# A change to a kernel

A Trainium2 kernel in Tile for eight cores. Each change is traced through the code before it is run; then its result is given, and at the end why.

## The inputs

From the reference program:

~~~python
kernel_name = 'mk_audio_tower_d1_tok_audfeat1024_r4_6f4d16'
~~~

The reference program's inputs, by name, type and shape, before any split over the cores:

~~~text
x: bfloat16 [8, 750, 256]
L0_tok_conv_w: bfloat16 [256, 256, 2]
L0_tok_conv_b: bfloat16 [256]
L0_tok_ln_gamma: bfloat16 [256]
L0_tok_ln_beta: bfloat16 [256]
L0_attn_Wq: bfloat16 [1024, 256]
L0_attn_Wk: bfloat16 [256, 256]
L0_attn_Wv: bfloat16 [256, 256]
L0_attn_Wo: bfloat16 [256, 1024]
L0_ffn_wg1: bfloat16 [256, 64]
L0_ffn_bg1: bfloat16 [64]
L0_ffn_wg2: bfloat16 [64, 8]
L0_ffn_w_in: bfloat16 [8, 256, 512]
L0_ffn_w_out: bfloat16 [8, 512, 256]
~~~

## The kernel

This version passes the check below. Lines that stand in the diff are not repeated here, as marked.

~~~python
import concourse.bass as bass
from concourse import mybir
F32 = mybir.dt.float32
BF16 = mybir.dt.bfloat16
F16 = mybir.dt.float16
ACT = mybir.ActivationFunctionType
ALU = mybir.AluOpType
AX = mybir.AxisListType
NT = 3
L = 750
S = 375
D = 256
# ... lines 13 to 18 stand in the diff
    nc = tc.nc
    pe, dve, act, pool, sp = nc.tensor, nc.vector, nc.scalar, nc.gpsimd, nc.sync
    out = outs[0]
    with (
# ... lines 23 to 34 stand in the diff
        warm = ct([128, 512], BF16, "warm")
        x_sb = ct([128, NT, 512], BF16, "x_sb")
        cw_sb = ct([128, 2, 512], BF16, "cw_sb")
        cb0 = ct([128, D], BF16, "cb0")
        on0 = ct([128, 128], BF16, "on0")
        nhalf = ct([128, 1], F32, "nhalf")
        econ = ct([128, NE], F32, "econ")
        dve.memset(idb[:], 0.0)
        dve.memset(cb0[:], 0.0)
        dve.memset(warm[:], 0.0)
        dve.memset(idl[:], 0.0)
        dve.memset(x_sb[:, 2, :], 0.0)
        dve.memset(on0[:], 1.0)
# ... lines 48 to 54 stand in the diff
        gam = ct([128, D], BF16, "gam")
        bet = ct([128, D], BF16, "bet")
        with tc.manual_schedule(engines={mybir.EngineType.Pool}):
            def eye(t, v):
                pool.affine_select(out=t[:], in_=t[:], compare_op=ALU.not_equal, fill=v, base=0,
                                   pattern=[[-1, 128]], channel_multiplier=1)
            eye(idb, 1.0)
            eye(idl, 0.5)
            pool.dma_start(out=gam[:], in_=ins["L0_tok_ln_gamma"][:].partition_broadcast(128))
            pool.dma_start(out=bet[:], in_=ins["L0_tok_ln_beta"][:].partition_broadcast(128))
            eye(idh, 1.0)
        xv = ins["x"].rearrange("a (t k) c -> (a t) (k c)", k=2)
        wq_sb = ct([128, 8, D], BF16, "wq_sb")
        wk_sb = ct([128, 2, D], BF16, "wk_sb")
        wv_sb = ct([128, 2, D], BF16, "wv_sb")
        wo_sb = ct([128, 2, 1024], BF16, "wo_sb")
        wg1 = ct([128, 2, 64], BF16, "wg1")
        bg1b = ct([64, 1], BF16, "bg1b")
        wg2b = ct([64, NE], BF16, "wg2b")
        win = ct([128, NE, 2, 512], BF16, "win")
        wout = ct([128, NE, 4, D], BF16, "wout")
        with tc.manual_schedule(engines={mybir.EngineType.SP}):
            sp.dma_start(out=x_sb[:, 0, :], in_=xv[0:128])
            act.dma_start(out=cw_sb[:], in_=ins["L0_tok_conv_w"].rearrange("(h p) i k -> p h (i k)", p=128))
            sp.dma_start(out=cb0[0:1, :], in_=ins["L0_tok_conv_b"].rearrange("(a c) -> a c", a=1))
            sp.dma_start(out=x_sb[:, 1, :], in_=xv[128:256])
            sp.dma_start(out=x_sb[0:LAST, 2, :], in_=xv[256:S])
            sp.dma_start(out=wq_sb[:], in_=ins["L0_attn_Wq"].rearrange("(m p) c -> p m c", p=128))
            sp.dma_start(out=wk_sb[:], in_=ins["L0_attn_Wk"].rearrange("(h p) c -> p h c", p=128))
            sp.dma_start(out=wv_sb[:], in_=ins["L0_attn_Wv"].rearrange("(h p) c -> p h c", p=128))
            sp.dma_start(out=wo_sb[:], in_=ins["L0_attn_Wo"].rearrange("(h p) c -> p h c", p=128))
            sp.dma_start(out=wg1[:], in_=ins["L0_ffn_wg1"].rearrange("(k p) g -> p k g", p=128))
            sp.dma_start(out=bg1b[:], in_=ins["L0_ffn_bg1"].rearrange("(g o) -> g o", o=1))
            sp.dma_start(out=wg2b[:], in_=ins["L0_ffn_wg2"][:, :])
            for e in range(0, NE, 2):
                for ee in range(2):
                    sp.dma_start(out=win[:, e + ee], in_=ins["L0_ffn_w_in"][e + ee].rearrange("(k p) f -> p k f", p=128))
                for ee in range(2):
                    sp.dma_start(out=wout[:, e + ee], in_=ins["L0_ffn_w_out"][e + ee].rearrange("(f p) d -> p f d", p=128))
# ... lines 94 to 100 stand in the diff
        cwT = ct([128, 4, D], BF16, "cwT")
        cwv = cw_sb[:].rearrange("p h (i k) -> p h k i", k=2)
        xT = ct([128, NT, 4, 128], BF16, "xT")
        h_sb = ct([128, NT, D], F32, "h_sb")
        xnT = ct([128, NT, 2, 128], BF16, "xnT")
        def xpose_x(i, copy):
            transposes([x_sb[:, i, j * 128:(j + 1) * 128] for j in range(4)], xT[:, i], copy)
        def stat_a(src, name):
            st = wk.tile([128, 6], F32, name=name + "st")
            dve.bn_stats(out=st[:], in_=src)
            mv = wk.tile([128, 2], F32, name=name + "mv")
            dve.bn_aggr(out=mv[:], in_=st[:])
            ve = wk.tile([128, 1], F32, name=name + "v")
            dve.tensor_scalar(out=ve[:], in0=mv[:, 1:2], scalar1=EPS, scalar2=None, op0=ALU.add)
            r = wk.tile([128, 1], F32, name=name + "r")
            pool.tensor_tensor(out=r[:], in0=ve[:], in1=nhalf[:], op=ALU.pow)
            return mv, r
        def stat_n(mv, r, name):
            nmr = wk.tile([128, 1], F32, name=name + "m")
# ... lines 120 to 126 stand in the diff
        def conv_main(i, ps):
# ... lines 128 to 136 stand in the diff
        pool.memset(V[:, :, :, 64:65], 1.0)
# ... lines 138 to 163 stand in the diff
                act.copy(out=wqT[:, kc, xx * 512:(xx + 1) * 512].rearrange("c (j u d) -> c u j d", u=2, j=4),
                         in_=pt[:, xx * 4:(xx + 1) * 4, :].rearrange("c m o -> c (m o)").rearrange("c (u j d) -> c u j d", u=2, j=4))
# ... lines 166 to 190 stand in the diff
            warmup(1)
# ... lines 192 to 392 stand in the diff
~~~

## The check

Each version is built for the chip and then run in the instruction-level simulator with its race detector on. The run must end, and the outputs must be finite and agree with the reference within bounds. A version can fail by a data race, a semaphore race, a deadlock, NaN or inf, wrong values, a read of memory that it has not written, or a refusal by the build. The simulator fills memory that was never written with NaN and refuses most reads of bytes that still belong to an earlier tile. Tile gives a tile its slot at its first write; tiles of one tag take their slots in the order in which the code first writes them, while other ready work may be reordered; a deadlock over slots is found when the kernel is built. The race detector takes semaphore waits and drains, with what follows from them, as order. Queue order serves between TensorE's matmuls and transposes, except in the row-tile case below; on another engine it does not order a compute instruction's write after an earlier compute instruction's read, whatever the distance. It also counts as data races, when nothing orders them, two engines on one PSUM bank and 32-partition quadrant, reads included; two matmuls from different row tiles of one tiling mode into one bank and quadrant; and two Pool instructions in which different Q7 cores both read or both write the same 16 partitions, the cores being counted from each operand's start partition. A wait on an engine's compute instruction covers its earlier compute instructions. Most reads of SBUF or PSUM bytes last written under another tensor's name are refused, padding included.

## Change 1, to the kernel above

~~~diff
--- before.py
+++ after.py
@@ -13,6 +13,21 @@
 NE = 8
 EPS = 1e-5
 LAST = S - 2 * 128
+ORDER = """
+bn1 zg2 ag1 bgc:A ep1 Qc0b hz2 S0:0 wo1:0 Vc0 th0:A pw1 bn2 S1:1 nm1 ag2 xn1:A ep2 mk0 th1:A xnT1:1 xnc1 pw2 A0.0 Q1a:0 woc1:A mk1 A0.1 nm2
+K1:0 A0.2 Q1b:1 xn2:A Kc1 A0.3 V1:1 A1.0 Qc1b:A xnT2:1 A0.4 Vc1:A S5:1 A1.1 xnc2 T0:0 A1.2 th5:A Qc1a K2:0 V2:1 A1.3 Kc2:A S2:0 A1.4 mk5
+Vc2:A Q2a:1 ex0:A A5.0 T1:1 th2:A A5.1 PV0:01 ex1:A N0.0 S3:0 mk2 N0.1 T5:0 Qc2a:A A2.0 PV1:01 ex5:A S8:1 N1.0 A2.1 th8:A N1.1 T2:1 th3:A
+mk8 S7:1 PV5:0 ex2:A A8.0 mk3 S4:0 N5.0 oT0:0 A8.1 th4:A A3.0 PV2:1 T8:1 oc0:A mk4 N2.0 S9:0 A3.1 th9:A A4.0 T3:0 th7:A mk9 S6:0 N2.1 A4.1
+ex3:A W0:1 mk7 A9.0 th6:A A7.0 Q2b:1 ex8:A mk6 h0.0 T4:0 A9.1 Qc2b:A PV8:1 A6.0 ex4:A T9:1 N8.0 S10:0 A6.1 S11:1 ex9:A N8.1 T6:0 h0.1 N5.1
+th10:A PV3:1 h0.2 A7.1 PV9:0 ex6:A h0.3 S13:0 mk10 N9.0 N3.0 N9.1 T7:1 N3.1 th13:A hp0 PV4:0 A10.0 PV6:1 ex7:A S12:0 y0 mk13 A10.1 yT0:0
+th12:A N4.0 yc0 T10:1 N6.0 N4.1 th11:A mk12 G0.0:0 N6.1 A13.0 ex10:A mk11 A12.0 PV7:0 ge0.0:A r0:1 A13.1 oT1:0 A11.0 G0.2:1 A12.1 A11.1
+T12:1 oc1 ge0.2:A G0.3:0 N7.0 N7.1 rg0:A T13:0 ge0.3:A rl0:0 PV10:1 l0.0 G0.1:1 l0.1 N10.0 l0.2 N10.1 lp0 H0.0:0 ge0.1:A W1:1 ex12:A g0.0
+g0.1 g0.2 g0.3 ac0.0 ex13:A h1.0 T11:1 h1.1 PV12:0 ex11:A PV13:1 h1.2 N12.0 h1.3 N13.0 N12.1 hp1 N13.1 PV11:0 y1 H0.1:1 N11.0 N11.1 yT1:0
+oT2:1 ac0.1 H0.2:0 oc2:A yc1 r1:1 G1.0:0 ac0.2 rg1:A G1.3:1 ge1.0:A rl1:0 W2:1 l1.0 l1.1 ge1.3:A l1.2 lp1 G1.1:0 h2.0 h2.1 H1.0:0 h2.2
+ge1.1:A h2.3 g1.0 hp2 g1.1 g1.2 G1.2:1 y2 g1.3 ac1.0 yT2:0 H1.1:1 ge1.2:A yc2 r2:0 G2.0:0 ac1.1 rg2:A rl2:0 G2.1:1 ge2.0:A l2.0 l2.1 l2.2
+lp2 H1.2:1 ge2.1:A H2.0:0 ac1.2 G2.2:0 g2.0 g2.1 g2.2 g2.3 ac2.0 H2.1:1 ge2.2:A G2.3:1 ac2.1 H2.2:0 ge2.3:A H1.3:1 ac2.2 ac1.3 H2.3:0 H0.3:1
+ac2.3 ac0.3
+""".split()
 def input_shard_spec():
     return {"x": (("core_a", "core_b", "hbm"), None, None)}
 def kernel(tc, ins, outs):
@@ -23,12 +38,18 @@
         tc.tile_pool(name="const", bufs=1) as const,
         tc.tile_pool(name="wk", bufs=3) as wk,
         tc.tile_pool(name="att", bufs=4) as att,
-        tc.tile_pool(name="psS", bufs=2, space=bass.MemoryType.PSUM) as psS,
-        tc.tile_pool(name="psT", bufs=2, space=bass.MemoryType.PSUM) as psT,
-        tc.tile_pool(name="psM", bufs=2, space=bass.MemoryType.PSUM) as psM,
+        tc.tile_pool(name="hold", bufs=6) as hold,
+        tc.tile_pool(name="ps", bufs=1, space=bass.MemoryType.PSUM) as psum,
     ):
         def ct(shape, dt, name):
             return const.tile(shape, dt, name=name)
+        turn = {"s": 0, "m": 0, "t": 0}
+        def bank(kind, slot=None, dt=None):
+            if slot is None:
+                slot = turn[kind]
+                turn[kind] = 1 - slot
+            shape, std = {"s": ([128, 2, 512], F32), "m": ([128, 512], F32), "t": ([128, 8, 128], BF16)}[kind]
+            return psum.tile(shape, dt or std, name="%s%d" % (kind, slot))
         idb = ct([128, 128], BF16, "idb")
         idl = ct([128, 128], BF16, "idl")
         idh = ct([128, 128], F16, "idh")
@@ -48,7 +69,7 @@
         dve.memset(nhalf[:], -0.5)
         dve.memset(idh[:], 0.0)
         dve.memset(econ[:], 2.718281828459045)
-        wps = psM.tile([128, 512], F32, name="m")
+        wps = bank("m")
         def warmup(n):
             for _ in range(n):
                 pe.matmul(wps[:], lhsT=warm[:, 0:128], rhs=warm[:], start=True, stop=True)
@@ -94,7 +115,7 @@
         bg1 = ct([64, 1], F32, "bg1")
         wg2 = ct([64, NE], F32, "wg2")
         def transposes(blocks, dst, copy, dt=BF16, ident=None):
-            pt = psT.tile([128, 8, 128], BF16, name="pt")
+            pt = bank("t")
             for k, b in enumerate(blocks):
                 pe.transpose(pt[:, k, :], b, idb[:])
             copy(out=dst, in_=pt[:, 0:len(blocks), :])
@@ -120,7 +141,7 @@
             dve.scalar_tensor_tensor(out=nmr[:], in0=mv[:, 0:1], scalar=-1.0, in1=r[:], op0=ALU.mult, op1=ALU.mult)
             return nmr
         def conv_pre(i):
-            ps = psM.tile([128, 512], F32, name="m")
+            ps = bank("m")
             for j in range(4):
                 pe.matmul(ps[:, (j % 2) * 128:(j % 2 + 1) * 128], lhsT=xT[:, i, j, :], rhs=idl[:], start=(j == 0), stop=False)
             return ps
@@ -128,9 +149,6 @@
             for j in range(4):
                 pe.matmul(ps[:, 0:D], lhsT=xT[:, i, j, :], rhs=cwT[:, j, :], start=False, stop=False)
             pe.matmul(ps[:, 0:D], lhsT=on0[:], rhs=cb0[:], start=False, stop=True)
-        def ln_apply(src, name, dst):
-            mv, r = stat_a(src, name)
-            dve.tensor_scalar(out=dst, in0=src, scalar1=mv[:, 0:1], scalar2=r[:], op0=ALU.subtract, op1=ALU.mult)
         QT = ct([128, NT, 8, 128], BF16, "QT")
         KT = ct([128, 2, NT, 128], BF16, "KT")
         V = ct([128, NT, 4, 65], BF16, "V")
@@ -138,26 +156,28 @@
         wqT = ct([128, 2, 1024], BF16, "wqT")
         wkvT = ct([128, 2, 512], BF16, "wkvT")
         woT = ct([128, 8, D], BF16, "woT")
-        def qkv(i, cq):
-            ps = psM.tile([128, 512], F32, name="m")
-            qs = psS.tile([128, 2, 512], F32, name="s")
-            qv = qs[:].rearrange("p x (j n) -> p x j n", j=4)
+        def qkv_k(i):
+            kp = bank("m")
             for xx in range(2):
                 for kc in range(2):
-                    pe.matmul(ps[:, xx * 128:(xx + 1) * 128], lhsT=wkvT[:, kc, xx * 128:(xx + 1) * 128], rhs=xnT[:, i, kc, :],
+                    pe.matmul(kp[:, xx * 128:(xx + 1) * 128], lhsT=wkvT[:, kc, xx * 128:(xx + 1) * 128], rhs=xnT[:, i, kc, :],
                               start=(kc == 0), stop=(kc == 1))
-            for m in range(8):
-                xx, j = divmod(m, 4)
+            dve.tensor_copy(out=KT[:, :, i, :], in_=kp[:, 0:256].rearrange("p (x n) -> p x n", x=2))
+        def qkv_q(i, xx):
+            qs = bank("s")
+            for j in range(4):
+                m = xx * 4 + j
                 for kc in range(2):
-                    pe.matmul(qs[:, xx, j * 128:(j + 1) * 128], lhsT=wqT[:, kc, m * 128:(m + 1) * 128], rhs=xnT[:, i, kc, :], start=(kc == 0), stop=(kc == 1))
+                    pe.matmul(qs[:, 0, j * 128:(j + 1) * 128], lhsT=wqT[:, kc, m * 128:(m + 1) * 128], rhs=xnT[:, i, kc, :],
+                              start=(kc == 0), stop=(kc == 1))
+            return qs
+        def qkv_v(i):
+            vp = bank("m")
             for kc in range(2):
-                pe.matmul(ps[:, 256:512], lhsT=xnT[:, i, kc, :], rhs=wkvT[:, kc, 256:512], start=(kc == 0), stop=(kc == 1))
-            dve.tensor_copy(out=KT[:, :, i, :], in_=ps[:, 0:256].rearrange("p (x n) -> p x n", x=2))
-            cq[0](out=QT[:, i, 0:4, :], in_=qv[:, 0])
-            dve.tensor_copy(out=V[:, i, :, 0:64], in_=ps[:, 256:512].rearrange("p (g d) -> p g d", g=4))
-            cq[1](out=QT[:, i, 4:8, :], in_=qv[:, 1])
+                pe.matmul(vp[:, 0:256], lhsT=xnT[:, i, kc, :], rhs=wkvT[:, kc, 256:512], start=(kc == 0), stop=(kc == 1))
+            return vp
         def wq_prep(kc):
-            pt = psT.tile([128, 8, 128], BF16, name="pt")
+            pt = bank("t")
             for m in range(8):
                 pe.transpose(pt[:, m, :], wq_sb[:, m, kc * 128:(kc + 1) * 128], idb[:])
             for xx in range(2):
@@ -166,25 +186,17 @@
         def wkv_prep():
             transposes([w[:, hh, kc * 128:(kc + 1) * 128] for kc in range(2) for w in (wk_sb, wv_sb) for hh in range(2)],
                        wkvT[:].rearrange("p k (m c) -> p (k m) c", m=4), act.copy)
-        def wo_prep():
-            for ch in range(2):
-                transposes([wo_sb[:, ch, m * 128:(m + 1) * 128] for m in range(8)],
-                           woT[:, :, ch * 128:(ch + 1) * 128], act.copy)
+        def wo_prep(ch):
+            transposes([wo_sb[:, ch, m * 128:(m + 1) * 128] for m in range(8)],
+                       woT[:, :, ch * 128:(ch + 1) * 128], act.copy)
         EV, EA, EP = dve.tensor_copy, act.copy, mybir.EngineType
         IDN = ACT.Identity
-        def ln_z(i, ps, mv, r):
-            nmr = stat_n(mv, r, "n0")
+        def ln_z(i, ps, nmr, r):
             z = wk.tile([128, D], F32, name="z")
             act.activation(out=z[:], in_=ps[:, 0:D], func=IDN, scale=r[:], bias=nmr[:])
             zg = wk.tile([128, D], F32, name="zg")
             pool.tensor_tensor(out=zg[:], in0=z[:], in1=gam[:], op=ALU.mult)
             pool.tensor_tensor(out=h_sb[:, i, :], in0=zg[:], in1=bet[:], op=ALU.add)
-        def front_z(i):
-            mv, r = stat_a(h_sb[:, i, :], "n1")
-            nmr = stat_n(mv, r, "n1")
-            xn = wk.tile([128, D], BF16, name="xn")
-            act.activation(out=xn[:], in_=h_sb[:, i, :], func=IDN, scale=r[:], bias=nmr[:])
-            transposes([xn[:, 0:128], xn[:, 128:256]], xnT[:, i], EV)
         with tc.manual_schedule(engines={EP.PE, EP.Activation, EP.DVE, EP.Pool}):
             warmup(4)
             xpose_x(0, EV)
@@ -192,201 +204,326 @@
             transposes([cwv[:, h, j // 2, (j % 2) * 128:(j % 2 + 1) * 128] for j in range(4) for h in range(2)],
                        cwT[:].rearrange("p j (h o) -> p (j h) o", h=2), EV)
             p0 = conv_pre(0)
-            xpose_x(1, EA)
+            xpose_x(1, EV)
+            xpose_x(2, EA)
             conv_main(0, p0)
-            wq_prep(0)
             p1 = conv_pre(1)
             conv_main(1, p1)
+            wq_prep(0)
             wq_prep(1)
-            xpose_x(2, EA)
             wkv_prep()
             mv0, r0 = stat_a(p0[:, 0:D], "n0")
             a0 = wk.tile([128, D], F32, name="a")
             dve.scalar_tensor_tensor(out=a0[:], in0=p0[:, 0:D], scalar=mv0[:, 0:1], in1=gam[:], op0=ALU.subtract, op1=ALU.mult)
             mv1, r1 = stat_a(p1[:, 0:D], "n0")
             dve.scalar_tensor_tensor(out=h_sb[:, 0, :], in0=a0[:], scalar=r0[:], in1=bet[:], op0=ALU.mult, op1=ALU.add)
-            mvx, rx = stat_a(h_sb[:, 0, :], "n1")
-            ln_z(1, p1, mv1, r1)
             p2 = conv_pre(2)
             conv_main(2, p2)
+            mvx, rx = stat_a(h_sb[:, 0, :], "n1")
+            nmr1 = stat_n(mv1, r1, "n0")
+            mv2, r2 = stat_a(p2[:, 0:D], "n0")
+            ln_z(1, p1, nmr1, r1)
+            wo_prep(0)
             xn0 = wk.tile([128, D], BF16, name="xn")
             dve.tensor_scalar(out=xn0[:], in0=h_sb[:, 0, :], scalar1=mvx[:, 0:1], scalar2=rx[:], op0=ALU.subtract, op1=ALU.mult)
+            nmr2 = stat_n(mv2, r2, "n0")
+            z2 = wk.tile([128, D], F32, name="z")
+            act.activation(out=z2[:], in_=p2[:, 0:D], func=IDN, scale=r2[:], bias=nmr2[:])
             transposes([xn0[:, 0:128], xn0[:, 128:256]], xnT[:, 0], EV)
-            qkv(0, (EA, EA))
-            mv2, r2 = stat_a(p2[:, 0:D], "n0")
-            ln_z(2, p2, mv2, r2)
+            qkv_k(0)
+            q0a = qkv_q(0, 0)
+            act.copy(out=QT[:, 0, 0:4, :], in_=q0a[:, 0].rearrange("p (j n) -> p j n", j=4))
+            q0b = qkv_q(0, 1)
+            v0 = qkv_v(0)
         SC = 1.0 / 8.0 / 30.0
         O_sb = [ct([128, 16, 64], BF16, "O%d" % i) for i in range(NT)]
         KA = KT[:].rearrange("p x t n -> p x (t n)")
         NJ = (4, 2, 1)
-        def stage_a(u):
-            i, xx, j0 = u
+        units = [(i, xx, j0) for i in range(NT) for xx in range(2) for j0 in range(0, 4, NJ[i])]
+        NU = len(units)
+        h2 = ct([128, NT, D], F32, "h2")
+        x2T = ct([128, NT, 2, 128], BF16, "x2T")
+        gates = ct([128, NT, NE], F32, "gates")
+        ob = [ct([128, D], BF16, "ob%d" % i) for i in range(NT)]
+        ev = [ct([128, 8, D], BF16, "ev%d" % i) for i in range(NT)]
+        tt = [ct([128, 2 * NJ[u[0]], (u[0] + 1) * 128], F16, "t%d" % n) for n, u in enumerate(units)]
+        T = {"Q0b": q0b, "V0": v0, "z2": z2}
+        ops = {}
+        count = [0]
+        def sm(shape, dt, name):
+            count[0] += 1
+            return ct(shape, dt, "%s_%d" % (name, count[0]))
+        def copier(eng):
+            return act.copy if eng == "A" else dve.tensor_copy
+        def add(name, fn, *args):
+            ops[name] = lambda slot, eng: fn(name, slot, eng, *args)
+        def stat_ops(pre, names, src):
+            def f0(n, s, e):
+                T[pre + "st"] = sm([128, 6], F32, "st")
+                dve.bn_stats(out=T[pre + "st"][:], in_=src())
+            def f1(n, s, e):
+                T[pre + "mv"] = sm([128, 2], F32, "mv")
+                dve.bn_aggr(out=T[pre + "mv"][:], in_=T[pre + "st"][:])
+            def f2(n, s, e):
+                T[pre + "ve"] = sm([128, 1], F32, "ve")
+                dve.tensor_scalar(out=T[pre + "ve"][:], in0=T[pre + "mv"][:, 1:2], scalar1=EPS, scalar2=None, op0=ALU.add)
+            def f3(n, s, e):
+                T[pre + "r"] = sm([128, 1], F32, "rr")
+                pool.tensor_tensor(out=T[pre + "r"][:], in0=T[pre + "ve"][:], in1=nhalf[:], op=ALU.pow)
+            for n, f in zip(names, (f0, f1, f2, f3)):
+                add(n, f)
+        def f_zg2(n, s, e):
+            T["zg"] = sm([128, D], F32, "zg")
+            pool.tensor_tensor(out=T["zg"][:], in0=T["z2"][:], in1=gam[:], op=ALU.mult)
+        def f_hz2(n, s, e):
+            pool.tensor_tensor(out=h_sb[:, 2, :], in0=T["zg"][:], in1=bet[:], op=ALU.add)
+        add("zg2", f_zg2)
+        add("hz2", f_hz2)
+        def f_nm(n, s, e, i):
+            T[n] = sm([128, 1], F32, "nmr")
+            dve.scalar_tensor_tensor(out=T[n][:], in0=T["x%dmv" % i][:, 0:1], scalar=-1.0, in1=T["x%dr" % i][:], op0=ALU.mult, op1=ALU.mult)
+        def f_xn(n, s, e, i):
+            T[n] = sm([128, D], BF16, "xn")
+            act.activation(out=T[n][:], in_=h_sb[:, i, :], func=IDN, scale=T["x%dr" % i][:], bias=T["nm%d" % i][:])
+        def f_tr(n, s, e, blocks, ident, dt):
+            T[n] = bank("t", s, dt)
+            for k, b in enumerate(blocks()):
+                pe.transpose(T[n][:, k, :], b, ident[:])
+        def f_cp(n, s, e, src, dst, view):
+            copier(e)(out=dst(), in_=view(T[src]))
+        def halves(key):
+            return lambda: [T[key][:, 0:128], T[key][:, 128:256]]
+        def f_K(n, s, e, i):
+            T[n] = bank("m", s)
+            for xx in range(2):
+                for kc in range(2):
+                    pe.matmul(T[n][:, xx * 128:(xx + 1) * 128], lhsT=wkvT[:, kc, xx * 128:(xx + 1) * 128], rhs=xnT[:, i, kc, :],
+                              start=(kc == 0), stop=(kc == 1))
+        def f_Q(n, s, e, i, xx):
+            T[n] = bank("s", s)
+            for j in range(4):
+                m = xx * 4 + j
+                for kc in range(2):
+                    pe.matmul(T[n][:, 0, j * 128:(j + 1) * 128], lhsT=wqT[:, kc, m * 128:(m + 1) * 128], rhs=xnT[:, i, kc, :],
+                              start=(kc == 0), stop=(kc == 1))
+        def f_V(n, s, e, i):
+            T[n] = bank("m", s)
+            for kc in range(2):
+                pe.matmul(T[n][:, 0:256], lhsT=xnT[:, i, kc, :], rhs=wkvT[:, kc, 256:512], start=(kc == 0), stop=(kc == 1))
+        for i in range(NT):
+            if i:
+                stat_ops("x%d" % i, ["%s%d" % (k, i) for k in ("bn", "ag", "ep", "pw")], lambda i=i: h_sb[:, i, :])
+                add("nm%d" % i, f_nm, i)
+                add("xn%d" % i, f_xn, i)
+                add("xnT%d" % i, f_tr, halves("xn%d" % i), idb, BF16)
+                add("xnc%d" % i, f_cp, "xnT%d" % i, lambda i=i: xnT[:, i], lambda p: p[:, 0:2, :])
+                add("K%d" % i, f_K, i)
+                add("Kc%d" % i, f_cp, "K%d" % i, lambda i=i: KT[:, :, i, :], lambda p: p[:, 0:256].rearrange("p (x n) -> p x n", x=2))
+                add("Q%da" % i, f_Q, i, 0)
+                add("Q%db" % i, f_Q, i, 1)
+                add("Qc%da" % i, f_cp, "Q%da" % i, lambda i=i: QT[:, i, 0:4, :], lambda p: p[:, 0].rearrange("p (j n) -> p j n", j=4))
+                add("V%d" % i, f_V, i)
+            add("Qc%db" % i, f_cp, "Q%db" % i, lambda i=i: QT[:, i, 4:8, :], lambda p: p[:, 0].rearrange("p (j n) -> p j n", j=4))
+            add("Vc%d" % i, f_cp, "V%d" % i, lambda i=i: V[:, i, :, 0:64], lambda p: p[:, 0:256].rearrange("p (g d) -> p g d", g=4))
+        add("wo1", f_tr, lambda: [wo_sb[:, 1, m * 128:(m + 1) * 128] for m in range(8)], idb, BF16)
+        add("woc1", f_cp, "wo1", lambda: woT[:, :, 128:256], lambda p: p[:])
+        def f_bgc(n, s, e):
+            act.copy(out=bg1[:], in_=bg1b[:])
+            act.copy(out=wg2[:], in_=wg2b[:])
+        add("bgc", f_bgc)
+        def f_S(n, s, e, i, xx, j0):
             K = (i + 1) * 128
-            nj = NJ[i]
-            nh = 2 * nj
-            s = psS.tile([128, 2, 512], F32, name="s")
-            for jj in range(nj):
+            T[n] = bank("s", s)
+            for jj in range(NJ[i]):
                 for v in range(2):
-                    pe.matmul(s[:, v, jj * K:(jj + 1) * K], lhsT=QT[v * 64:(v + 1) * 64, i, xx * 4 + j0 + jj, :],
+                    pe.matmul(T[n][:, v, jj * K:(jj + 1) * K], lhsT=QT[v * 64:(v + 1) * 64, i, xx * 4 + j0 + jj, :],
                               rhs=KA[v * 64:(v + 1) * 64, xx, 0:K], start=True, stop=True)
-            t = att.tile([128, nh, K], F16, name="t%d" % i)
-            act.activation(out=t[:].rearrange("p (u j) k -> p u (j k)", u=2), in_=s[:, :, 0:nj * K], func=ACT.Tanh, scale=SC)
-            pool.affine_select(out=t[:, :, K - 128:K], in_=t[:, :, K - 128:K], compare_op=ALU.is_ge, fill=-100.0, base=0,
+        def f_th(n, s, e, k, i):
+            act.activation(out=tt[k][:].rearrange("p (u j) k -> p u (j k)", u=2), in_=T["S%d" % k][:, :, 0:NJ[i] * (i + 1) * 128],
+                           func=ACT.Tanh, scale=SC)
+        def f_mk(n, s, e, k, i):
+            K = (i + 1) * 128
+            nh = 2 * NJ[i]
+            pool.affine_select(out=tt[k][:, :, K - 128:K], in_=tt[k][:, :, K - 128:K], compare_op=ALU.is_ge, fill=-100.0, base=0,
                                pattern=[[0, nh], [-1, 128]], channel_multiplier=1)
             if i == 2:
-                pool.affine_select(out=t[:, :, 0:128], in_=t[:, :, 0:128], compare_op=ALU.is_gt, fill=-100.0, base=0,
+                pool.affine_select(out=tt[k][:, :, 0:128], in_=tt[k][:, :, 0:128], compare_op=ALU.is_gt, fill=-100.0, base=0,
                                    pattern=[[0, nh], [1, 128]], channel_multiplier=-1)
-            mx = att.tile([128, nh], F32, name="mx%d" % i)
-            if i == 2:
-                f1 = att.tile([128, nh, K], F16, name="f1%d" % i)
-                for hh in range(nh):
-                    dve.tensor_scalar(out=f1[:, hh, :], in0=t[:, hh, :], scalar1=0.0, scalar2=-1000.0, op0=ALU.add, op1=ALU.max,
-                                      accum_out=mx[:, hh:hh + 1])
-            else:
-                f1 = att.tile([128, nh, K // 2], F16, name="f1%d" % i)
-                dve.tensor_tensor(out=f1[:], in0=t[:, :, 0:K // 2], in1=t[:, :, K // 2:K], op=ALU.max)
-                f2 = att.tile([128, nh, K // 4], F16, name="f2%d" % i)
-                dve.tensor_tensor(out=f2[:], in0=f1[:, :, 0:K // 4], in1=f1[:, :, K // 4:K // 2], op=ALU.max)
-                dve.tensor_reduce(out=mx[:], in_=f2[:], axis=AX.X, op=ALU.max)
+        def f_fold1(n, s, e, k):
+            T["f1", k] = att.tile([128, 8, 64], F16, name="fa")
+            dve.tensor_tensor(out=T["f1", k][:], in0=tt[k][:, :, 0:64], in1=tt[k][:, :, 64:128], op=ALU.max)
+        def f_fold2(n, s, e, k):
+            T["f2", k] = att.tile([128, 8, 32], F16, name="fb")
+            dve.tensor_tensor(out=T["f2", k][:], in0=T["f1", k][:, :, 0:32], in1=T["f1", k][:, :, 32:64], op=ALU.max)
+        def f_red(n, s, e, k):
+            T["mx", k] = att.tile([128, 8], F16, name="mxa")
+            dve.tensor_reduce(out=T["mx", k][:], in_=T["f2", k][:], axis=AX.X, op=ALU.max)
+        def f_dup(n, s, e, k):
+            T["m2", k] = att.tile([128, 8, 2], F16, name="m2a")
+            dve.tensor_copy(out=T["m2", k][:], in_=T["mx", k][:].unsqueeze(2).to_broadcast([128, 8, 2]))
+        def f_sub0(n, s, e, k):
+            tv = tt[k][:].rearrange("p h (a b) -> p h a b", b=2)
+            dve.tensor_tensor(out=tv, in0=tv, in1=T["m2", k][:].unsqueeze(2).to_broadcast([128, 8, 64, 2]), op=ALU.subtract)
+        def f_max(n, s, e, k, i):
+            nh = 2 * NJ[i]
+            T["mx", k] = att.tile([128, nh], F32, name="mx%d" % i)
+            junk = att.tile([128, nh, (i + 1) * 128], F16, name="jk%d" % i)
             for hh in range(nh):
-                dve.tensor_scalar(out=t[:, hh, :], in0=t[:, hh, :], scalar1=mx[:, hh:hh + 1], scalar2=None, op0=ALU.subtract)
-            return (t,)
-        def stage_b(u, t):
-            i, xx, j0 = u
-            K = (i + 1) * 128
-            nj = NJ[i]
-            nh = 2 * nj
-            nb = i + 1
-            pt = psT.tile([128, 8, 128], F16, name="pt")
-            for hh in range(nh):
-                for b in range(nb):
-                    pe.transpose(pt[:, hh * nb + b, :], t[:, hh, b * 128:(b + 1) * 128], idh[:])
-            pT = att.tile([128, 8, 128], F16, name="pT")
-            act.activation(out=pT[:, 0:nh * nb, :], in_=pt[:, 0:nh * nb, :], func=ACT.Exp, scale=30.0)
-            og = O_sb[i][:].rearrange("p (x u j) d -> p x u j d", x=2, u=2)
-            for v0, nv in (((0, 1), (1, 1)) if i == 0 else ((0, 2),)):
-                o = psM.tile([128, 512], F32, name="m")
-                n = nv * nj
-                ov = o[:, 0:n * 65].rearrange("p (h d) -> p h d", h=n)
-                for q in range(n):
+                dve.tensor_scalar(out=junk[:, hh, :], in0=tt[k][:, hh, :], scalar1=0.0, scalar2=-1000.0, op0=ALU.add, op1=ALU.max,
+                                  accum_out=T["mx", k][:, hh:hh + 1])
+        def f_sub(n, s, e, k, i):
+            for hh in range(2 * NJ[i]):
+                dve.tensor_scalar(out=tt[k][:, hh, :], in0=tt[k][:, hh, :], scalar1=T["mx", k][:, hh:hh + 1], scalar2=None, op0=ALU.subtract)
+        def f_ex(n, s, e, k, i):
+            nblk = 2 * NJ[i] * (i + 1)
+            T["pT", k] = hold.tile([128, 8, 128], F16, name="pT")
+            act.activation(out=T["pT", k][:, 0:nblk, :], in_=T["T%d" % k][:, 0:nblk, :], func=ACT.Exp, scale=30.0)
+        def parts(i):
+            return ((0, 1), (1, 1)) if i == 0 else ((0, 2),)
+        def f_PV(n, s, e, k, i, xx):
+            nj, nb = NJ[i], i + 1
+            T[n] = []
+            for sl, (v0, nv) in zip(s, parts(i)):
+                o = bank("m", sl)
+                cnt = nv * nj
+                ov = o[:, 0:cnt * 65].rearrange("p (h d) -> p h d", h=cnt)
+                for q in range(cnt):
                     hh = v0 * nj + q
                     for b in range(nb):
-                        pe.matmul(ov[:, q, :], lhsT=pT[:, hh * nb + b, :], rhs=V[:, b, 2 * xx + hh // nj, :],
+                        pe.matmul(ov[:, q, :], lhsT=T["pT", k][:, hh * nb + b, :], rhs=V[:, b, 2 * xx + hh // nj, :],
                                   start=(b == 0), stop=(b == nb - 1))
-                rc = att.tile([128, n, 1], F32, name="rc%d" % i)
+                T[n].append((v0, nv, cnt, ov))
+        def f_rc(n, s, e, k, i):
+            T["rc", k] = []
+            for v0, nv, cnt, ov in T["PV%d" % k]:
+                rc = att.tile([128, cnt, 1], F32, name="rc%d_%d" % (i, v0))
                 dve.reciprocal(out=rc[:], in_=ov[:, :, 64:65])
+                T["rc", k].append(rc)
+        def f_nrm(n, s, e, k, i, xx, j0):
+            nj = NJ[i]
+            og = O_sb[i][:].rearrange("p (x u j) d -> p x u j d", x=2, u=2)
+            for (v0, nv, cnt, ov), rc in zip(T["PV%d" % k], T["rc", k]):
                 dve.tensor_tensor(out=og[:, xx, v0:v0 + nv, j0:j0 + nj, :],
                                   in0=ov[:, :, 0:64].rearrange("p (u j) d -> p u j d", u=nv),
                                   in1=rc[:].rearrange("p (u j) o -> p u j o", u=nv).to_broadcast([128, nv, nj, 64]), op=ALU.mult)
-        h2 = ct([128, NT, D], F32, "h2")
-        x2T = ct([128, NT, 2, 128], BF16, "x2T")
-        gates = ct([128, NT, NE], F32, "gates")
-        def project(i):
+        for k, (i, xx, j0) in enumerate(units):
+            add("S%d" % k, f_S, i, xx, j0)
+            add("th%d" % k, f_th, k, i)
+            add("mk%d" % k, f_mk, k, i)
+            if i == 0:
+                for q, f in enumerate((f_fold1, f_fold2, f_red, f_dup, f_sub0)):
+                    add("A%d.%d" % (k, q), f, k)
+            else:
+                add("A%d.0" % k, f_max, k, i)
+                add("A%d.1" % k, f_sub, k, i)
+            add("T%d" % k, f_tr, lambda k=k, i=i: [tt[k][:, hh, b * 128:(b + 1) * 128] for hh in range(2 * NJ[i]) for b in range(i + 1)], idh, F16)
+            add("ex%d" % k, f_ex, k, i)
+            add("PV%d" % k, f_PV, k, i, xx)
+            add("N%d.0" % k, f_rc, k, i)
+            add("N%d.1" % k, f_nrm, k, i, xx, j0)
+        def f_W(n, s, e, i):
+            T[n] = bank("m", s)
+            for m in range(8):
+                pe.matmul(T[n][:, 0:D], lhsT=T["oTs%d" % i][:, m, :], rhs=woT[:, m, :], start=(m == 0), stop=(m == 7))
+        def f_oc(n, s, e, i):
+            T["oTs%d" % i] = ct([128, 8, 128], BF16, "oTs%d" % i)
+            copier(e)(out=T["oTs%d" % i][:], in_=T["oT%d" % i][:])
+        def f_h(n, s, e, i):
+            dve.tensor_tensor(out=h2[:, i, :], in0=T["W%d" % i][:, 0:D], in1=h_sb[:, i, :], op=ALU.add)
+        def f_y(n, s, e, i):
+            T[n] = sm([128, D], BF16, "xn2")
+            dve.tensor_scalar(out=T[n][:], in0=h2[:, i, :], scalar1=T["h%dmv" % i][:, 0:1], scalar2=T["h%dr" % i][:],
+                              op0=ALU.subtract, op1=ALU.mult)
+        def f_r(n, s, e, i):
+            T[n] = bank("m", s)
+            for kc in range(2):
+                pe.matmul(T[n][0:64, 0:128], lhsT=wg1[:, kc, :], rhs=x2T[:, i, kc, :], start=(kc == 0), stop=(kc == 1))
+        def f_rg(n, s, e, i):
+            T[n] = sm([64, 128], F32, "gT")
+            act.activation(out=T[n][:], in_=T["r%d" % i][0:64, 0:128], func=ACT.Gelu, bias=bg1[:], scale=1.0)
+        def f_rl(n, s, e, i):
+            T[n] = bank("m", s)
+            pe.matmul(T[n][:, 0:NE], lhsT=T["rg%d" % i][:], rhs=wg2[:], start=True, stop=True)
+        def f_l0(n, s, e, i):
+            T["lg", i] = sm([128, NE], F32, "lg")
+            dve.tensor_copy(out=T["lg", i][:], in_=T["rl%d" % i][:, 0:NE])
+        def f_l1(n, s, e, i):
+            T["m8", i] = sm([128, 8], F32, "m8")
+            dve.max(out=T["m8", i][:], in_=T["lg", i][:])
+        def f_l2(n, s, e, i):
+            T["dl", i] = sm([128, NE], F32, "dl")
+            dve.tensor_scalar(out=T["dl", i][:], in0=T["lg", i][:], scalar1=T["m8", i][:, 0:1], scalar2=None, op0=ALU.subtract)
+        def f_lp(n, s, e, i):
+            T["ex8", i] = sm([128, NE], F32, "ex8")
+            pool.tensor_tensor(out=T["ex8", i][:], in0=econ[:], in1=T["dl", i][:], op=ALU.pow)
+        def f_g0(n, s, e, i):
+            T["sm", i] = sm([128, 1], F32, "sm")
+            dve.tensor_reduce(out=T["sm", i][:], in_=T["ex8", i][:], axis=AX.X, op=ALU.add)
+        def f_g1(n, s, e, i):
+            T["rs", i] = sm([128, 1], F32, "rs")
+            dve.reciprocal(out=T["rs", i][:], in_=T["sm", i][:])
+        def f_g2(n, s, e, i):
+            T["sel", i] = sm([128, NE], F32, "sel")
+            dve.tensor_scalar(out=T["sel", i][:], in0=T["lg", i][:], scalar1=T["m8", i][:, 1:2], scalar2=T["rs", i][:],
+                              op0=ALU.is_ge, op1=ALU.mult)
+        def f_g3(n, s, e, i):
+            dve.tensor_tensor(out=gates[:, i, :], in0=T["ex8", i][:], in1=T["sel", i][:], op=ALU.mult)
+        def f_G(n, s, e, i, p):
+            T[n] = bank("s", s)
+            for ee in range(2):
+                for f in range(4):
+                    for kc in range(2):
+                        pe.matmul(T[n][:, ee, f * 128:(f + 1) * 128], lhsT=win[:, 2 * p + ee, kc, f * 128:(f + 1) * 128],
+                                  rhs=x2T[:, i, kc, :], start=(kc == 0), stop=(kc == 1))
+        def f_ge(n, s, e, i, p):
+            T[n] = hold.tile([128, 2, 4, 128], BF16, name="hT")
+            act.activation(out=T[n][:].rearrange("p e f n -> p e (f n)"), in_=T["G%d.%d" % (i, p)][:], func=ACT.Gelu)
+        def f_H(n, s, e, i, p):
+            T[n] = bank("m", s)
+            for ee in range(2):
+                for f in range(4):
+                    pe.matmul(T[n][:, ee * D:(ee + 1) * D], lhsT=T["ge%d.%d" % (i, p)][:, ee, f, :], rhs=wout[:, 2 * p + ee, f, :],
+                              start=(f == 0), stop=(f == 3))
+        accs = {}
+        seen = {i: 0 for i in range(NT)}
+        def f_ac(n, s, e, i, p):
+            for ee in range(2):
+                seen[i] += 1
+                acc = accs.get(i, h2[:, i, :])
+                dst = ob[i][:] if seen[i] == NE else wk.tile([128, D], F32, name="acc%d" % i)[:]
+                x = 2 * p + ee
+                dve.scalar_tensor_tensor(out=dst, in0=T["H%d.%d" % (i, p)][:, ee * D:(ee + 1) * D], scalar=gates[:, i, x:x + 1],
+                                         in1=acc, op0=ALU.mult, op1=ALU.add)
+                accs[i] = dst
+            if seen[i] == NE:
+                send(i)
+        for i in range(NT):
             of = O_sb[i][:].rearrange("p h d -> p (h d)")
-            oT = wk.tile([128, 8, 128], BF16, name="oT")
-            transposes([of[:, m * 128:(m + 1) * 128] for m in range(8)], oT[:], dve.tensor_copy)
-            ps = psM.tile([128, 512], F32, name="m")
-            for m in range(8):
-                pe.matmul(ps[:, 0:D], lhsT=oT[:, m, :], rhs=woT[:, m, :], start=(m == 0), stop=(m == 7))
-            dve.tensor_tensor(out=h2[:, i, :], in0=ps[:, 0:D], in1=h_sb[:, i, :], op=ALU.add)
-            xn2 = wk.tile([128, D], BF16, name="xn2")
-            ln_apply(h2[:, i, :], "n2", xn2[:])
-            transposes([xn2[:, 0:128], xn2[:, 128:256]], x2T[:, i], dve.tensor_copy)
-        def route(i):
-            ps = psM.tile([128, 512], F32, name="m")
-            for kc in range(2):
-                pe.matmul(ps[0:64, 0:128], lhsT=wg1[:, kc, :], rhs=x2T[:, i, kc, :], start=(kc == 0), stop=(kc == 1))
-            gT = wk.tile([64, 128], F32, name="gT")
-            act.activation(out=gT[:], in_=ps[0:64, 0:128], func=ACT.Gelu, bias=bg1[:], scale=1.0)
-            lp = psM.tile([128, 512], F32, name="m")
-            pe.matmul(lp[:, 0:NE], lhsT=gT[:], rhs=wg2[:], start=True, stop=True)
-            lg = wk.tile([128, NE], F32, name="lg")
-            dve.tensor_copy(out=lg[:], in_=lp[:, 0:NE])
-            mx = wk.tile([128, 8], F32, name="mx8")
-            dve.max(out=mx[:], in_=lg[:])
-            dl = wk.tile([128, NE], F32, name="dl")
-            dve.tensor_scalar(out=dl[:], in0=lg[:], scalar1=mx[:, 0:1], scalar2=None, op0=ALU.subtract)
-            ex = wk.tile([128, NE], F32, name="ex")
-            pool.tensor_tensor(out=ex[:], in0=econ[:], in1=dl[:], op=ALU.pow)
-            sm = wk.tile([128, 1], F32, name="sm")
-            dve.tensor_reduce(out=sm[:], in_=ex[:], axis=AX.X, op=ALU.add)
-            rs = wk.tile([128, 1], F32, name="rs")
-            dve.reciprocal(out=rs[:], in_=sm[:])
-            sel = wk.tile([128, NE], F32, name="sel")
-            dve.tensor_scalar(out=sel[:], in0=lg[:], scalar1=mx[:, 1:2], scalar2=rs[:], op0=ALU.is_ge, op1=ALU.mult)
-            dve.tensor_tensor(out=gates[:, i, :], in0=ex[:], in1=sel[:], op=ALU.mult)
-        ob = [ct([128, D], BF16, "ob%d" % i) for i in range(NT)]
-        def moe(i):
-            acc = h2[:, i, :]
-            for e0 in range(0, NE, 2):
-                hp = psS.tile([128, 2, 512], F32, name="s")
-                for ee in range(2):
-                    for f in range(4):
-                        for kc in range(2):
-                            pe.matmul(hp[:, ee, f * 128:(f + 1) * 128], lhsT=win[:, e0 + ee, kc, f * 128:(f + 1) * 128],
-                                      rhs=x2T[:, i, kc, :], start=(kc == 0), stop=(kc == 1))
-                hT = att.tile([128, 2, 4, 128], BF16, name="hT")
-                act.activation(out=hT[:].rearrange("p e f n -> p e (f n)"), in_=hp[:], func=ACT.Gelu)
-                op = psM.tile([128, 512], F32, name="m")
-                for ee in range(2):
-                    for f in range(4):
-                        pe.matmul(op[:, ee * D:(ee + 1) * D], lhsT=hT[:, ee, f, :], rhs=wout[:, e0 + ee, f, :],
-                                  start=(f == 0), stop=(f == 3))
-                for ee in range(2):
-                    e = e0 + ee
-                    if e == NE - 1:
-                        dst = ob[i][:]
-                    else:
-                        nacc = wk.tile([128, D], F32, name="acc")
-                        dst = nacc[:]
-                    dve.scalar_tensor_tensor(out=dst, in0=op[:, ee * D:(ee + 1) * D], scalar=gates[:, i, e:e + 1],
-                                             in1=acc, op0=ALU.mult, op1=ALU.add)
-                    acc = dst
-        ev = [ct([128, 8, D], BF16, "ev%d" % i) for i in range(NT)]
-        def send(cc, i):
-            inc = cc.remote_dma_broadcast_einops(ev[i][:], ob[i][:], remote_sem=cc.sems[i], repeat="R p f -> S p R f")
-            cc.wait_inc(cc.sems[i], inc, acquire=[ev[i][:]])
-            n = 128 if i < 2 else LAST
-            sp.dma_start(out=out[:, i * 128:i * 128 + n, :].rearrange("r p f -> p r f"), in_=ev[i][0:n])
-        units = {i: [(i, xx, j0) for xx in range(2) for j0 in range(0, 4, NJ[i])] for i in range(NT)}
-        pend = []
-        def drain(depth):
-            while len(pend) > depth:
-                v, st = pend.pop(0)
-                stage_b(v, *st)
-        def push(us, depth=3):
-            for u in us:
-                pend.append((u, stage_a(u)))
-                drain(depth)
+            add("oT%d" % i, f_tr, lambda of=of: [of[:, m * 128:(m + 1) * 128] for m in range(8)], idb, BF16)
+            add("oc%d" % i, f_oc, i)
+            add("W%d" % i, f_W, i)
+            add("h%d.0" % i, f_h, i)
+            stat_ops("h%d" % i, ["h%d.1" % i, "h%d.2" % i, "h%d.3" % i, "hp%d" % i], lambda i=i: h2[:, i, :])
+            add("y%d" % i, f_y, i)
+            add("yT%d" % i, f_tr, halves("y%d" % i), idb, BF16)
+            add("yc%d" % i, f_cp, "yT%d" % i, lambda i=i: x2T[:, i], lambda p: p[:, 0:2, :])
+            for n, f in (("r%d", f_r), ("rg%d", f_rg), ("rl%d", f_rl), ("l%d.0", f_l0), ("l%d.1", f_l1), ("l%d.2", f_l2), ("lp%d", f_lp),
+                         ("g%d.0", f_g0), ("g%d.1", f_g1), ("g%d.2", f_g2), ("g%d.3", f_g3)):
+                add(n % i, f, i)
+            for p in range(4):
+                for c, f in (("G", f_G), ("ge", f_ge), ("H", f_H), ("ac", f_ac)):
+                    add("%s%d.%d" % (c, i, p), f, i, p)
         with (
-            tc.manual_schedule(engines={EP.Activation}),
-            tc.collective(replica_groups=[list(range(8))], shared_outs=[e[:] for e in ev], sems=NT) as cc,
+            tc.manual_schedule(engines={EP.PE, EP.Activation, EP.DVE, EP.Pool}),
+            tc.collective(replica_groups=[list(range(8))], shared_outs=[v[:] for v in ev], sems=NT) as cc,
         ):
-            push(units[0][:1])
-            front_z(1)
-            push(units[0][1:])
-            front_z(2)
-            qkv(1, (EA, EA))
-            push(units[1][:1])
-            wo_prep()
-            push(units[1][1:2])
-            qkv(2, (EA, EA))
-            push(units[1][2:])
-            push(units[2][:2])
-            project(0)
-            push(units[2][2:5])
-            project(1)
-            push(units[2][5:])
-            drain(0)
-            project(2)
-            act.copy(out=bg1[:], in_=bg1b[:])
-            act.copy(out=wg2[:], in_=wg2b[:])
-            route(0)
-            moe(0)
-            send(cc, 0)
-            route(1)
-            moe(1)
-            send(cc, 1)
-            route(2)
-            moe(2)
-            send(cc, 2)
+            def send(i):
+                inc = cc.remote_dma_broadcast_einops(ev[i][:], ob[i][:], remote_sem=cc.sems[i], repeat="R p f -> S p R f")
+                cc.wait_inc(cc.sems[i], inc, acquire=[ev[i][:]])
+                n = 128 if i < 2 else LAST
+                sp.dma_start(out=out[:, i * 128:i * 128 + n, :].rearrange("r p f -> p r f"), in_=ev[i][0:n])
+            for item in ORDER:
+                name, _, rest = item.partition(":")
+                slots = [int(ch) for ch in rest if ch.isdigit()]
+                eng = "A" if "A" in rest else "D"
+                ops[name](slots if name.startswith("PV") else (slots[0] if slots else None), eng)
~~~

### Trace

1. Hunks in order.
   - `ORDER` is a new token list: op name, slot digits, and `A` for ScalarE.
   - Pools `psS`/`psT`/`psM` become one PSUM pool `ps` with `bufs=1` and tags s0, s1, m0, m1, t0, t1. Pool `hold` (6 bufs) is new.
   - `bank()` gives a rotating or a named slot.
   - `wps`, `transposes` and `conv_pre` use `bank`, and `ln_apply` goes.
   - `qkv` splits into k, q and v, and `wo_prep` takes a channel half.
   - The prologue is reordered.
   - Attention, projection, routing and MoE become `ops` entries. `tt`, `oTs` and the `sm` tiles are constants.
   - The final loop runs ORDER with PE, Activation, DVE and Pool in manual order. `send` fires from `f_ac`.

2. PSUM space. An s tile is [128, 2, 512] F32, 4096 B, so two banks. An m tile is 2048 B and a t tile 8·128·2 = 2048 B, one bank each. The total is 2·2 + 2 + 2 = 8 banks, exactly the eight the Trainium skill states. An F16 t tile has the same size, so the tag does not grow.

3. Prologue rotation.
   - m: wps m0, p0 m1, p1 m0, p2 m1, kp m0, v0 m1. The p0 readers (`stat_a(p0…)`, `a0`) stand before `conv_pre(2)`. The p1 readers, ending in `ln_z(1, p1, nmr1, r1)`, stand before `qkv_k(0)`. The p2 reader z2 stands before `qkv_v(0)`.
   - s: q0a s0 is copied by ScalarE, and q0b s1 is left for `Qc0b`.
   - t: each `transposes` copies at once.
   - ScalarE reads p1 and p2 only after the statistics that DVE took from the same bank, since nmr depends on them. That orders the two readers.

4. Does ORDER reuse a slot before its old reader has been issued? The early s trips:
   - S0:0 follows the q0a copy, and S1:1 follows Qc0b.
   - Q1a:0 follows th0, and Q1b:1 follows th1.
   - S5:1 follows Qc1b, S2:0 follows Qc1a, and Q2a:1 follows th5.
   - S3:0 follows th2, S8:1 follows Qc2a, S7:1 follows th8, and S4:0 follows th3.
   - S9:0, S6:0, Q2b:1, S10:0, S11:1, S13:0 and S12:0 follow th4, th9, th7, th6, Qc2b, th10 and th13.
   - G0.0:0 follows th12, G0.2:1 follows th11, G0.3:0 follows ge0.0, and G0.1:1 follows ge0.2.
   - At the end G2.2:0 follows ge2.0 and G2.3:1 follows ge2.1.

   No s write precedes its predecessor's reader.

5. The m slots.
   - K1:0 follows the kp copy, V1:1 follows Vc0, K2:0 follows Kc1, and V2:1 follows Vc1.
   - PV0:01 follows Kc2 and Vc2. PV1:01 follows N0.1.
   - PV5:0 stays open until N5.1, and the next m0 user is PV9:0, just after it.
   - On m1, PV2, W0, PV8, PV3, PV6, r0, PV10 and W1 each follow N1.1, N2.1, h0.0, N8.1, N3.1, N6.1, rg0 and N10.1 in turn.
   - Last trips: H2.2:0 after ac2.0, H1.3:1 after ac2.1, H2.3:0 after ac2.2, H0.3:1 after ac1.3.

   This chain is closed as well.

6. The t slots.
   - T0:0 follows woc1, T1:1 follows xnc2, T5:0 follows ex0, and T2:1 follows ex1.
   - oT0:0 follows ex5, T3:0 follows oc0, yT0:0 follows ex6, and oT1:0 follows yc0.
   - T13:0 follows oc1, yT1:0 follows ex13, oT2:1 follows ex11, and yT2:0 follows yc1.

   All are in order.

7. Are values produced before use?
   - S8 (i=2, xx=0) needs Qc2a and Kc2, and both stand earlier. S10 needs Qc2b, also earlier.
   - oT1 needs N2 to N5, and N4.1 is earlier. oT2 needs N6 to N13, and N11.1 stands just before.
   - Each mk precedes its A op. y0 follows hp0, ac0.0 follows g0.3, ac1.0 follows g1.3, and ac2.0 follows g2.3.
   - `bgc:A` writes bg1 and wg2 before rg0 and rl0.
   - `T` keys match their writers, and the lambdas bind i and k by default arguments.

8. Rotating SBUF tags. The suspicious one is `hT`, with 6 bufs and writes in the order ge0.0, 0.2, 0.3, 0.1, 1.0, 1.3, 1.1, 1.2, 2.0 and so on. ge0.3 is read only by H0.3, the last matmul op. Would the ninth tile wait for the third's slot? Under strict rotation it would: ge2.0 would wait on H0.3, which stands behind H2.0 on PE. However, slots come from a free pool. At ge2.0 only 0.3, 1.3 and 1.2 are unread, so released slots exist. At no point are more than about four live. The question therefore closes on the free pool.

9. Other tags. `pT` is read nearly in write order. `mx2`/`jk2` see 8, 9, 7, 6, then 10 after A8.1. `acc0` keeps one last tile from ac0.2 to ac0.3, in its own tag with 3 bufs. `rc1_0` has four uses in four bufs.

10. SBUF bytes per partition, rounded to 32.
    - Constants through woT are 81376. O, h2, x2T, gates, ob and ev add 24672, giving 106048.
    - tt is 2·2048 + 4·2048 + 8·1536 = 24576, giving 130624.
    - `sm` tiles are 5120 + 1376, giving 137120, and oTs is 6144, giving 143264.
    - wk is 3·6944 = 20832, giving 164096.
    - att is 4·5376 = 21504, giving 185600.
    - hold is 6·4096 = 24576, giving 210176.

    The limit of about 208 KiB is 212992, so 2816 B remain. It fits, narrowly.

11. Operand legality.
    - `f_red` writes an F16 maximum of F16 values. A maximum rounds nothing, though a builder check on narrow reductions could object; the Trainium skill does not say.
    - `f_dup` broadcasts [128, 8] to [128, 8, 2]. `f_sub0` has three free dims, as `f_nrm` has.
    - GpSimd touches SBUF only, z2, gam, tt and econ among its operands. Its operands all start at partition 0, so each core stays on its own partitions.
    - `f_th` reads NJ·K columns (512, 512, 384), all written. `f_ex` reads 8, 8 and 6 blocks, all written. Q copies read bank 0 only, which is written.

12. Row tiles. S matmuls with v=0 and v=1 sit on different row tiles and write `T[n][:, v, …]`, which are different banks. The next use of each waits on a reader. Accumulation groups in K, H and PV run one after another, so a later start clears no open group.

13. Values. For i=0, F16 minus an exact F16 maximum gives the former result. For i=1 the maximum moves to the accumulator form used for i=2. The MoE sum uses `seen`, so H1.3 before ac2.2 is harmless, and ob is written on the eighth term.

14. `send` now fires for 1, then 2, then 0, each with its own `cc.sems[i]`, the same on all cores. No later Pool compute waits behind them. How the collective queues under Pool's manual order is not printed.

15. Weighing. The slot chains close, the data order closes and the space fits by 2816 B. The riskiest new access is ge2.0 while ge0.3 stays held; free-pool slot choice closes it. The residual risks are that pool and the F16 reduction. The forecast is that the check passes.

Verdict before the run: it passes the check (chance of passing: 77 in 100).

### Result

The version passed the check.

## Why change 1 passed

A near version deadlocked:

~~~text
concourse.bass_interp.DeadlockException: Deadlock detected!
Tile acc_1536 (needed by I-1537, InstTensorScalarPtr from kernel.py::492) is waiting for a slot of tag 'acc' (without tag= or offset=, a tile's tag is its name) of pool 'wk' (bufs=3); all of that tag's slots are held by acc_1305, acc_1508, acc_1534.
Tile m0_1570 (needed by I-1571, InstMatmult from kernel.py::482) is waiting for a slot of tag 'm0' (without tag= or offset=, a tile's tag is its name) of pool 'ps' (bufs=1); all of that tag's slots are held by m0_1497.
If the tiles on a line above must be live at the same time, raise bufs= for their tag or give some of them another tag.
[cut]
~~~

From that version to this one:

~~~diff
--- before.py
+++ after.py
@@ -39,4 +39,5 @@
         tc.tile_pool(name="wk", bufs=3) as wk,
         tc.tile_pool(name="att", bufs=4) as att,
+        tc.tile_pool(name="hold", bufs=6) as hold,
         tc.tile_pool(name="ps", bufs=1, space=bass.MemoryType.PSUM) as psum,
     ):
@@ -249,6 +250,8 @@
         T = {"Q0b": q0b, "V0": v0, "z2": z2}
         ops = {}
+        count = [0]
         def sm(shape, dt, name):
-            return wk.tile(shape, dt, name=name)
+            count[0] += 1
+            return ct(shape, dt, "%s_%d" % (name, count[0]))
         def copier(eng):
             return act.copy if eng == "A" else dve.tensor_copy
@@ -374,6 +377,6 @@
         def f_ex(n, s, e, k, i):
             nblk = 2 * NJ[i] * (i + 1)
-            T["pT", k] = ct([128, nblk, 128], F16, "pT%d" % k)
-            act.activation(out=T["pT", k][:], in_=T["T%d" % k][:, 0:nblk, :], func=ACT.Exp, scale=30.0)
+            T["pT", k] = hold.tile([128, 8, 128], F16, name="pT")
+            act.activation(out=T["pT", k][:, 0:nblk, :], in_=T["T%d" % k][:, 0:nblk, :], func=ACT.Exp, scale=30.0)
         def parts(i):
             return ((0, 1), (1, 1)) if i == 0 else ((0, 2),)
@@ -474,5 +477,5 @@
                                   rhs=x2T[:, i, kc, :], start=(kc == 0), stop=(kc == 1))
         def f_ge(n, s, e, i, p):
-            T[n] = att.tile([128, 2, 4, 128], BF16, name="hT")
+            T[n] = hold.tile([128, 2, 4, 128], BF16, name="hT")
             act.activation(out=T[n][:].rearrange("p e f n -> p e (f n)"), in_=T["G%d.%d" % (i, p)][:], func=ACT.Gelu)
         def f_H(n, s, e, i, p):
@@ -488,5 +491,5 @@
                 seen[i] += 1
                 acc = accs.get(i, h2[:, i, :])
-                dst = ob[i][:] if seen[i] == NE else sm([128, D], F32, "acc")[:]
+                dst = ob[i][:] if seen[i] == NE else wk.tile([128, D], F32, name="acc%d" % i)[:]
                 x = 2 * p + ee
                 dve.scalar_tensor_tensor(out=dst, in0=T["H%d.%d" % (i, p)][:, ee * D:(ee + 1) * D], scalar=gates[:, i, x:x + 1],
~~~

The weak place is the MoE accumulator chain. ORDER interleaves three chunks: `ac0.2` runs early and `ac0.3` last, `ac1.2` precedes `ac2.0`, and `ac1.3` comes after `ac2.2`. When `ac2.0` runs, chunk 0's newest partial sum and chunk 1's are both still unread. The first step of chunk 2 reads `h2`; from its second step on, chunk 2 also needs its old tile while it writes the new one. That makes four live accumulators.

The near version named them all `acc` through `sm(...)`, one tag in `wk` with bufs=3. Its message shows `acc_1536` waiting while `acc_1305`, `acc_1508` and `acc_1534` hold every slot; these are likely the last tiles of `ac0.2` and `ac1.2` and the first of `ac2.0`. The holders' readers stand at or behind the stuck DVE instruction, so nothing frees a slot. `m0_1570`, likely `H2.2:0`, then waits for `m0_1497`, likely `H2.0:0`, whose second half `ac2.0` cannot read.

This version writes `wk.tile([128, D], F32, name="acc%d" % i)[:]`. Each chunk has its own tag of three slots and at most two live tiles. The rule comes from the message and the language: tiles of one tag share its `bufs` slots, and a slot is freed only after its readers.

On a chip. No chip run of this version is shown, and a pass in the simulator leaves that open.

The trace in hindsight. The forecast was right. Step 9 decided it: "`acc0` keeps one last tile from ac0.2 to ac0.3, in its own tag with 3 bufs". It did not count the four tiles that would be live together under one shared tag, and step 15 ranked `ge2.0` as the riskiest access instead. The recount of step 10 again gives 210176 B, with 2816 B left.

Step 8 rested on a free pool. The near message supports it: `acc_1305` is still held although, by ORDER, the six tiles of `ac1.0` to `ac1.2` came after it, more than strict rotation over three slots allows. The pass settles step 11's doubt about the F16 reduction and step 14's about the collective under manual Pool order, for this checker.

To carry over. When a fixed instruction order interleaves several accumulation chains, count for each tag the unread partial results of all chains plus the tile being written, and compare that with `bufs`; for tiles of one pool without `tag=` or `offset=`, give each chain its own tag in the count only if the name really differs.
